# A change to a kernel

A Trainium2 kernel in raw Bass. Each change is traced through the code before it is run; then its result is given, and at the end why.

## The inputs

The reference program's inputs, by name, type and shape:

~~~text
L0_attn_x: float32 [2, 1024, 256]
L0_attn_W_in: float32 [1344, 256]
L0_attn_conv_w: float32 [768, 4]
L0_attn_dt_bias: float32 [64]
L0_attn_A_log: float32 [64]
L0_attn_D: float32 [64]
L0_attn_norm_w: float32 [512]
L0_attn_W_out: float32 [256, 512]
L0_ffn_w_gate: float32 [256, 8]
L0_ffn_w_gate_up: float32 [8, 256, 256]
L0_ffn_w_down: float32 [8, 128, 256]
L0_ffn_w_sh_gate_up: float32 [256, 1024]
L0_ffn_w_sh_down: float32 [512, 256]
L1_attn_w_qkv: float32 [768, 256]
L1_attn_b_qkv: float32 [768]
L1_attn_w_out: float32 [256, 256]
L1_attn_b_out: float32 [256]
L1_ffn_w1: float32 [1024, 256]
L1_ffn_b1: float32 [1024]
L1_ffn_w2: float32 [256, 1024]
L1_ffn_b2: float32 [256]
L2_attn_ln_scale: float32 [256]
L2_attn_ln_bias: float32 [256]
L2_attn_mix_k: float32 [256]
L2_attn_mix_v: float32 [256]
L2_attn_mix_r: float32 [256]
L2_attn_time_first: float32 [256]
L2_attn_time_decay: float32 [256]
L2_attn_Wk: float32 [256, 256]
L2_attn_Wv: float32 [256, 256]
L2_attn_Wr: float32 [256, 256]
L2_attn_Wo: float32 [256, 256]
L2_ffn_wq_gate: int32 [704, 256]
L2_ffn_s_gate: float32 [704]
L2_ffn_wq_up: int32 [704, 256]
L2_ffn_s_up: float32 [704]
L2_ffn_wq_down: int32 [256, 704]
L2_ffn_s_down: float32 [256]
L3_attn_ln1_g: float32 [256]
L3_attn_ln1_b: float32 [256]
L3_attn_ln2_g: float32 [256]
L3_attn_ln2_b: float32 [256]
L3_attn_tm_g: float32 [256]
L3_attn_tm_b: float32 [256]
L3_attn_time_decay: float32 [256]
L3_attn_time_first: float32 [256]
L3_attn_Wk: float32 [256, 256]
L3_attn_Wv: float32 [256, 256]
L3_attn_Wr: float32 [256, 256]
L3_attn_Wo: float32 [256, 256]
L3_attn_bo: float32 [256]
L3_attn_cm_g: float32 [256]
L3_attn_cm_b: float32 [256]
L3_attn_Wck: float32 [256, 1024]
L3_attn_Wcv: float32 [1024, 256]
L3_attn_Wcr: float32 [256, 256]
L3_ffn_router_weight: float32 [8, 256]
L3_ffn_router_bias: float32 [8]
L3_ffn_gate_up_proj: float32 [8, 256, 512]
L3_ffn_gate_up_proj_bias: float32 [8, 512]
L3_ffn_down_proj: float32 [8, 256, 256]
L3_ffn_down_proj_bias: float32 [8, 256]
~~~

## The kernel

This version passes the check below. Parts that the changes do not touch are left out, as marked.

~~~python
from contextlib import ExitStack
import concourse.bass as bass
from concourse import mybir
from concourse.alu_op_type import AluOpType as ALU
F32 = mybir.dt.float32
BF16 = mybir.dt.bfloat16
I32 = mybir.dt.int32
U32 = mybir.dt.uint32
ACT = mybir.ActivationFunctionType
AX = mybir.AxisListType
P = 128
BATCH, SEQ, DIM = 2, 1024, 256
TOKENS = BATCH * SEQ
TILES = TOKENS // P
GROUP = 512
GT = GROUP // P
HALVES = SEQ // GROUP
# ... lines 18 to 23 left out
SHARED = 4
# ... lines 25 to 47 left out
class Event:
    def __init__(self, sem, per, credit=0, base=0):
        self.sem, self.per, self.credit, self.base = sem, per, credit, base
    def grant(self, eng):
        eng.sem_inc(self.sem, self.credit)
    def done(self, trip, n=None):
        n = self.per - 1 if n is None else n
        return self.base + self.credit + trip * self.per + n + 1
    def room(self, trip, n=0):
        return self.base + trip * self.per + n + 1
# ... lines 58 to 63 left out
    def wait_filled(self, eng, trip, n):
        eng.wait_ge(self.filled.sem, self.filled.done(trip, n))
def spread(ap, axis, n):
    wide = ap.unsqueeze(axis)
    shape = list(wide.shape)
    shape[axis] = n
    return wide.broadcast_to(shape)
def layer0(nc, mem, ctx, io):
    sb, ps, sem = mem.scoped(ctx, "l0")
    BLK = 32
    NB = P // BLK
    PIECES, PH = 4, HEADS // 4
    x, ident, ones = mem.x, mem.ident, mem.ones
    col, row = mem.col, mem.l0_row
    w = mem.l0
    before = sb("before", [P, 1, P])
    after = sb("after", [P, P])
# ... lines 81 to 83 left out
    moments = sb("moments", [P, TILES, 2])
    rstd = sb("rstd", [P, TILES])
    xn = sb("xn", [P, GT, DIM])
# ... lines 87 to 119 left out
    turn = sb("turn", [P, NB, BLK])
# ... lines 121 to 130 left out
    bank = [ps(f"l0_b{i}", [P, GROUP]) for i in range(8)]
# ... lines 132 to 211 left out
        last = TOKENS // GROUP - 1
# ... lines 213 to 371 left out
    def _(act):
        act.wait_ge(mem.l0_row_ready, 16)
        nc.scalar.activation(exp_a[:, :], row("A_log"), ACT.Exp).then_inc(expa_ready.sem, 1)
        with act.Fori(0, BATCH) as b:
            with act.Fori(0, HALVES) as half:
# ... lines 377 to 395 left out
                def softplus():
# ... lines 397 to 402 left out
                    nc.scalar.activation(dta[:, :, :], dta[:, :, :], ACT.Ln, bias=1.0).then_inc(soft_ready.sem, 1)
# ... lines 404 to 440 left out
                def exps(c, k):
# ... lines 442 to 447 left out
                    nc.scalar.activation(e[:, k, :, :], part.rearrange("p i h -> p h i"),
                                         ACT.Exp, scale=-1.0).then_inc(e_ready.sem, 1)
# ... lines 450 to 470 left out
    def _(pool):
# ... lines 472 to 494 left out
        nc.gpsimd.tensor_tensor(rstd[:, :], moments[:, :, 1], mem.neg_half[:, :], ALU.pow).then_inc(rstd_ready.sem, 1)
# ... lines 496 to 500 left out
        with pool.Fori(0, BATCH) as b:
            with pool.Fori(0, HALVES) as half:
# ... lines 503 to 507 left out
                def differences(c):
                    pool.wait_ge(bc_landed, 16 * NB * (g * NCH + c + 1))
                    for k in range(PIECES):
                        heads = slice(k * PH, (k + 1) * PH)
                        nc.gpsimd.tensor_tensor(bc[:, :, heads], bc[:, :, heads], spread(lc[:, c, heads], 1, BLK),
                                                ALU.subtract).then_inc(dd_ready.sem, 1)
# ... lines 514 to 541 left out
    def _(dve):
        def down_add(g, n):
# ... lines 544 to 547 left out
            for i, t in enumerate(tiles):
                xt = x[:, g * GT + t, :]
                scale = comb[:, t, u - SHARED:u - SHARED + 1] if u >= SHARED else 1.0
# ... lines 551 to 577 left out
        dve.wait_ge(mem.x_ready, 16 * (TILES // GT))
# ... lines 579 to 584 left out
        nc.vector.tensor_scalar(moments[:, :, 1], moments[:, :, 1], 1e-5, None, ALU.add).then_inc(
# ... lines 586 to 758 left out
    def bank(self, job):
        return self.banks[:, self.place[job][0], :]
# ... lines 761 to 765 left out
    def wait_filled(self, eng, trip, job):
        b, n = self.place[job]
        eng.wait_ge(self.filled[b].sem, self.filled[b].done(trip, n))
# ... lines 769 to 773 left out
def layer1(nc, mem, ctx, io):
    sb, ps, sem = mem.scoped(ctx, "l1")
    x, ident, ones, col, row, w = mem.x, mem.ident, mem.ones, mem.col, mem.row, mem.l1
    stats = sb("stats", [P, TILES, 6])
    moments = sb("moments", [P, TILES, 2])
    rstd = sb("rstd", [P, TILES])
    xn = sb("xn", [P, GT, DIM])
# ... lines 781 to 817 left out
    jobs = Jobs(mem, banks, BATCH, order)
    moments_ready = Event(mem.moments_ready, 1, base=1)
    rstd_ready = Event(mem.rstd_ready, 1, base=1)
    xn_ready = Event(sem("l1_xn_ready"), HALVES)
    xnT_dve = Event(sem("l1_xnT_dve"), HALVES)
    xnT_act = Event(sem("l1_xnT_act"), HALVES)
    bias_added = Event(sem("l1_bias_added"), HALVES)
    q_ready = Event(sem("l1_q_ready"), DK * HALVES)
    v_ready = Event(sem("l1_v_ready"), 2 * HALVES)
    h_ready = Event(sem("l1_h_ready"), FFN_BLK * HALVES)
# ... lines 828 to 937 left out
    def _(act):
# ... lines 939 to 944 left out
        with act.Fori(0, BATCH) as b:
            for hf in range(HALVES):
# ... lines 947 to 950 left out
                for m in range(DK):
                    jobs.wait_filled(act, b, ("q", hf, m))
                    nc.scalar.activation(qT[:, m, half], jobs.bank(("q", hf, m)), ACT.Identity,
                                         bias=q_bias[:, m:m + 1]).then_inc(q_ready.sem, 1)
                    jobs.free(act.drain(), ("q", hf, m))
                for f in range(FFN_BLK):
                    jobs.wait_filled(act, b, ("f", hf, f))
                    nc.scalar.activation(hT[:, f, :], jobs.bank(("f", hf, f)), ACT.Gelu,
                                         bias=col("b1", f)).then_inc(h_ready.sem, 1)
                    jobs.free(act.drain(), ("f", hf, f))
            def turn(qt):
                jobs.wait_filled(act, b, ("t", qt, 1))
                if qt > 1:
                    jobs.wait_filled(act, b, ("o", qt - 2))
                nc.scalar.activation(pT[:, qt % 2, GT:, :],
                                     jobs.bank(("t", qt, 1)).rearrange("p (t q) -> p t q", t=GT),
                                     ACT.Copy).then_inc(pT_act.sem, 1)
                jobs.free(act.drain(), ("t", qt, 1))
# ... lines 969 to 983 left out
    def _(pool):
        pool.wait_ge(moments_ready.sem, moments_ready.done(0))
        nc.gpsimd.tensor_tensor(rstd[:, :], moments[:, :, 1], mem.neg_half[:, :], ALU.pow).then_inc(rstd_ready.sem, 1)
# ... lines 987 to 992 left out
        with pool.Fori(0, BATCH) as b:
            for hf in range(HALVES):
                pool.wait_ge(xn_ready.sem, xn_ready.done(b, hf))
                xg = x[:, bass.ds(b * HB_TILES + hf * GT, GT), :]
                nc.gpsimd.tensor_tensor(xg, xg, spread(bias_row[:, :], 1, GT), ALU.add).then_inc(bias_added.sem, 1)
# ... lines 998 to 1009 left out
    def _(dve):
# ... lines 1011 to 1017 left out
        nc.vector.tensor_scalar(moments[:, :, 1], moments[:, :, 1], 1e-5, None, ALU.add).then_inc(
# ... lines 1019 to 1043 left out
        with dve.Fori(0, BATCH) as b:
# ... lines 1045 to 1067 left out
            def turn(qt):
                jobs.wait_filled(dve, b, ("t", qt, 0))
                if qt > 1:
                    jobs.wait_filled(dve, b, ("o", qt - 2))
                nc.vector.tensor_copy(pT[:, qt % 2, 0:GT, :],
                                      jobs.bank(("t", qt, 0)).rearrange("p (t q) -> p t q", t=GT)).then_inc(
                    pT_dve.sem, 1)
                jobs.free(dve.drain(), ("t", qt, 0))
# ... lines 1076 to 1103 left out
def layer2(nc, mem, ctx, io):
    sb, ps, sem = mem.scoped(ctx, "l2")
    x, ident, ones, col, row, w = mem.x, mem.ident, mem.ones, mem.col, mem.row, mem.l2
    stats = sb("stats", [P, TILES, 6])
    moments = sb("moments", [P, TILES, 2])
    rstd = sb("rstd", [P, TILES])
    moments2 = sb("moments2", [P, GT, 2])
    rstd2 = sb("rstd2", [P, GT])
    xn = sb("xn", [P, GT, DIM])
# ... lines 1113 to 1116 left out
    x2 = part[:, :, :].rearrange("p a n -> p (a n)").rearrange("p (t d) -> p t d", t=GT)
# ... lines 1118 to 1141 left out
    jobs = Jobs(mem, banks, BATCH * HALVES, [(n, i % 8) for i, n in enumerate(names)])
# ... lines 1143 to 1161 left out
    def _(sp):
# ... lines 1163 to 1165 left out
        sp.dma_start(mem.slots_in.rearrange("(n p) d -> p n d", p=P),
                     spread(mem.zeros[:, :], 1, MOE_TILES)).then_inc(mem.cleared, 16)
    @block.tensor
    def _(pe):
        def mm(out, lhsT, rhs, start=True, stop=True):
            return nc.tensor.matmul(out, lhsT, rhs, start=start, stop=stop)
        def turn(g, name, src):
            for k in range(DK):
                jobs.wait_room(pe, g, (name, k))
                for t in range(GT):
                    last = nc.tensor.transpose(jobs.bank((name, k))[:, t * P:(t + 1) * P],
                                               src[:, t, k * P:(k + 1) * P], ident[:, :])
                jobs.fill(last, (name, k))
# ... lines 1179 to 1232 left out
    def _(act):
# ... lines 1234 to 1236 left out
        with act.Fori(0, BATCH) as b:
            with act.Fori(0, HALVES) as half:
                g = b * HALVES + half
                def silu(u):
# ... lines 1241 to 1243 left out
                    nc.scalar.activation(sg[0:rows, u % 2, :], jobs.bank(("g", u))[0:rows, :], ACT.Silu,
                                         scale=col("s_gate", u)[0:rows, :]).then_inc(silu_ready.sem, 1)
# ... lines 1246 to 1253 left out
                nc.scalar.activation(x2T[:, 1, 1:], jobs.bank(("x2T", 1)), ACT.Identity, bias=col("ln_bias", 1),
                                     scale=col("ln_scale", 1)).then_inc(xT_act.sem, 1)
                jobs.free(act.drain(), ("x2T", 1))
                silu(2)
                for name, dst in (("k", kk), ("v", vv)):
                    for n in range(DK):
                        jobs.wait_filled(act, g, (name, n))
                        nc.scalar.activation(dst[:, n, :], jobs.bank((name, n)), ACT.Copy).then_inc(kvr_ready.sem, 1)
                        jobs.free(act.drain(), (name, n))
                for n in range(DK):
                    jobs.wait_filled(act, g, ("r", n))
                    nc.scalar.activation(rr[:, n, :], jobs.bank(("r", n)), ACT.Sigmoid).then_inc(kvr_ready.sem, 1)
# ... lines 1266 to 1272 left out
    def _(pool):
        nc.gpsimd.memset(mem.zeros[:, :], 0.0).then_inc(mem.zeros_ready, 1)
        pool.wait_ge(moments_ready.sem, moments_ready.done(0))
        nc.gpsimd.tensor_tensor(rstd[:, :], moments[:, :, 1], mem.neg_half[:, :], ALU.pow).then_inc(rstd_ready.sem, 1)
        with pool.Fori(0, BATCH) as b:
            with pool.Fori(0, HALVES) as half:
# ... lines 1279 to 1283 left out
                nc.gpsimd.tensor_tensor(xg, xg, xn[:, :, :], ALU.add).then_inc(skip_added.sem, 1)
    @block.vector
    def _(dve):
# ... lines 1287 to 1295 left out
        nc.vector.tensor_scalar(moments[:, :, 1], moments[:, :, 1], 1e-5, None, ALU.add).then_inc(
# ... lines 1297 to 1304 left out
        with dve.Fori(0, BATCH) as b:
# ... lines 1306 to 1310 left out
            with dve.Fori(0, HALVES) as half:
# ... lines 1312 to 1381 left out
                nc.vector.tensor_tensor(c2[:, :, :], kk[:, :, :], pmax[:, :, 1:], ALU.subtract).then_inc(
# ... lines 1383 to 1387 left out
                for k in range(DK):
                    nc.vector.scalar_tensor_tensor(out=e2[:, k, :], in0=kk[:, k, :], scalar=col("time_first", k),
                                                   in1=q[:, k, :], op0=ALU.add, op1=ALU.subtract)
                dve.drain().then_inc(arg_ready.sem, 1)
                nc.vector.tensor_tensor(e1[:, :, :], pmax[:, :, 0:GROUP], q[:, :, :], ALU.subtract).then_inc(
# ... lines 1393 to 1424 left out
L3_EPS = 1e-12
# ... lines 1426 to 1428 left out
CM_BLK = 8
GROUPS = TOKENS // GROUP
TOP_K = 2
MOE_TILES = (TOP_K * TOKENS - N_EXP) // P + N_EXP
def moe_slot(i):
# ... lines 1434 to 1438 left out
    if i + 1 < MOE_TILES:
        steps.append(("tx", i + 1))
# ... lines 1441 to 1445 left out
def layer3(nc, mem, ctx, io, out):
    sb, ps, sem = mem.scoped(ctx, "l3")
    x, ident, ones, col, row, w = mem.x, mem.ident, mem.ones, mem.col, mem.row, mem.l3
    stats = sb("stats", [P, GT, 6])
    moments = sb("moments", [P, GT, 2])
    rstd = sb("rstd", [P, GT])
    xn = sb("xn", [P, TILES, DIM])
    tmp = sb("tmp", [P, GT, DIM])
# ... lines 1454 to 1459 left out
    x2 = sb("x2", [P, GT, DIM])
    xcT = sb("xcT", [P, DK, 1 + GROUP])
    rc = sb("rc", [P, GT, DIM])
# ... lines 1463 to 1465 left out
    vm = sb("vm", [P, HALVES, DK])
# ... lines 1467 to 1469 left out
    kcT = mem.region_c[:, 0:CM_BLK * GROUP].rearrange("p (a n) -> p a n", a=CM_BLK)
    rT = mem.region_c[:, CM_BLK * GROUP:CM_BLK * GROUP + DK * SEQ].rearrange("p (a n) -> p a n", a=DK)
    lg = sb("lg", [P, TILES, N_EXP])
    rank = sb("rank", [P, TILES, N_EXP])
    chosen = sb("chosen", [P, TILES, N_EXP])
    first = sb("first", [P, TILES, N_EXP])
    early = x2[:, :, :].rearrange("p t d -> p (t d)")
    prior = early[:, 0:P]
    total, upto, restart = [early[:, i * P:(i + 1) * P].rearrange("p (e t) -> p e t", e=N_EXP) for i in range(1, 4)]
    steps128 = sb("steps128", [P, TILES])
# ... lines 1480 to 1482 left out
    slot_f = sb("slot_f", [P, TOP_K, TILES])
    slot_u = sb("slot_u", [P, TOP_K, TILES], U32)
    owner = sb("owner", [P, MOE_TILES], I32)
    share = sb("share", [P, TOP_K, TILES])
# ... lines 1487 to 1490 left out
    hT = [mem.region_c[:, CM_BLK * GROUP + DK * SEQ:CM_BLK * GROUP + DK * SEQ + DIM].rearrange("p (k t) -> p k t", k=DK),
# ... lines 1492 to 1499 left out
    ones_b = sb("ones_b", [3, P], BF16)
    flat = xnT[:, :, :].rearrange("p a n -> p (a n)").rearrange("p (a d) -> p a d", d=DIM)
    got = [flat[:, i, :] for i in range(4)] + [dead[:, i, :] for i in range(4)]
    PAIRS = len(got) // TOP_K
# ... lines 1504 to 1524 stand in the diff
            names += [("xnT", n, k) for k in range(DK)]
        elif step == "route":
            names += [("route", n)]
        elif step == "dispatch":
            names += ["counts"]
        elif step == "turn_l":
            names += [("xl", n, k) for k in range(DK)]
        elif step == "mix":
            names += [("v", n, k) for k in range(DK)] + [("r", n, k) for k in range(DK)]
        elif step in ("tx", "gu", "th", "dn"):
            names += [(step, n)]
        elif step == "time_row":
            names += [("time_row", n)]
        elif step == "turn":
            names += [("to", n, t) for t in range(GT // 2)]
        elif step == "turn_c":
            names += [("xc", n, k) for k in range(DK)]
        elif step == "kc":
            names += [("rc", n, t) for t in range(GT // 2)] + [("kc", n, f) for f in range(CM_BLK)]
        elif step == "vc":
            names += [("vc", n, t) for t in range(GT // 2)]
# ... lines 1546 to 1557 stand in the diff
    turns = [(step, n) for step, n in PLAN if step in ("turn_x", "turn_l", "turn_c")]
    turned_at = {step: i for i, step in enumerate(turns)}
    turned_dve = Event(sem("l3_turned_dve"), len(turns))
    turned_act = Event(sem("l3_turned_act"), len(turns))
    mix_ready = Event(sem("l3_mix_ready"), GROUPS, credit=1)
    ranked = Event(sem("l3_ranked"), GROUPS)
# ... lines 1564 to 1576 left out
    oe_ready = Event(sem("l3_oe_ready"), MOE_TILES)
    oe_out = [sem(f"l3_oe_out{i}") for i in range(2)]
    added = Event(sem("l3_added"), TILES)
    out_written = sem("out_written")
# ... lines 1581 to 1588 stand in the diff
    def _(sp):
        sp.dma_start(bias_f[:, :], io["l3_bias"]).then_inc(bias_moved, 16)
        sp.wait_ge(bias_split, 1)
        for i in range(3):
# ... lines 1593 to 1599 left out
        sp.wait_ge(scattered, 16 * TOP_K * TILES)
        for i in range(3):
            load(i)
        for i in range(MOE_TILES + 2):
            if i + 3 < MOE_TILES:
                jobs.wait_filled(sp, 0, ("tx", i))
# ... lines 1606 to 1611 left out
        for g in range(GROUPS):
            sp.wait_ge(added.sem, added.done(0, (g + 1) * GT - 1))
            sp.dma_start(out_d[g], x[:, g * GT:(g + 1) * GT, :]).then_inc(out_written, 16)
        sp.wait_ge(out_written, 16 * GROUPS)
    @block.tensor
    def _(pe):
        def mm(out, lhsT, rhs, start=True, stop=True):
            return nc.tensor.matmul(out, lhsT, rhs, start=start, stop=stop)
        def turn_all(name, g, src, t0):
            for k in range(DK):
                jobs.wait_room(pe, 0, (name, g, k))
                for t in range(GT):
                    last = nc.tensor.transpose(jobs.bank((name, g, k))[:, t * P:(t + 1) * P],
                                               src[:, t0 + t, k * P:(k + 1) * P], ident[:, :])
                jobs.fill(last, (name, g, k))
        def turn_x(g):
            pe.wait_ge(normed_ready.sem, normed_ready.done(0, normed_at["nx", g]))
            turn_all("xnT", g, xn, g * GT)
        def route(g):
            pe.wait_ge(turned_dve.sem, turned_dve.done(0, turned_at["turn_x", g]))
            pe.wait_ge(turned_act.sem, turned_act.done(0, turned_at["turn_x", g]))
            jobs.wait_room(pe, 0, ("route", g))
            for t in range(GT):
                for k in range(DK):
                    last = mm(jobs.bank(("route", g))[:, N_EXP * t:N_EXP * (t + 1)], xnT[:, k, t * P:(t + 1) * P],
                              w.router[:, k, :], k == 0, k == DK - 1)
            jobs.fill(last, ("route", g))
        def dispatch(_):
            pe.wait_ge(consts_ready, 1)
            pe.wait_ge(ranked.sem, ranked.done(0, GROUPS - 1))
# ... lines 1642 to 1645 left out
        def tx(i):
            pe.wait_ge(xg_landed[i % 3], 16 * (i // 3 + 1))
            jobs.wait_room(pe, 0, ("tx", i))
            for k in range(DK):
                last = nc.tensor.transpose(jobs.bank(("tx", i))[:, k * P:(k + 1) * P], xg[i % 3][:, k * P:(k + 1) * P],
                                           ident[:, :])
            jobs.fill(last, ("tx", i))
# ... lines 1653 to 1683 left out
        def turn_l(g):
            pe.wait_ge(normed_ready.sem, normed_ready.done(0, normed_at["nm", g]))
            turn_all("xl", g, tmp, 0)
        def mix(g):
            pe.wait_ge(turned_dve.sem, turned_dve.done(0, turned_at["turn_l", g]))
            pe.wait_ge(turned_act.sem, turned_act.done(0, turned_at["turn_l", g]))
            for name, m, src in (("v", w.v, xlT[:, :, 1:]), ("r", w.r, mixT)):
                if name == "r":
                    pe.wait_ge(mix_ready.sem, mix_ready.done(0, g))
                for n in range(DK):
                    jobs.wait_room(pe, 0, (name, g, n))
                    for k in range(DK):
                        last = mm(jobs.bank((name, g, n)), m[:, k, n * P:(n + 1) * P], src[:, k, :],
                                  k == 0, k == DK - 1)
                    jobs.fill(last, (name, g, n))
        def time_row(b):
            pe.wait_ge(vmix_ready.sem, vmix_ready.done(0, b))
            jobs.wait_room(pe, 0, ("time_row", b))
            for n in range(DK):
                for k in range(DK):
                    last = mm(jobs.bank(("time_row", b))[:, n:n + 1], w.o[:, k, n * P:(n + 1) * P], vmix[:, k:k + 1],
                              k == 0, k == DK - 1)
            jobs.fill(last, ("time_row", b))
        def turn(g):
            pe.wait_ge(to_ready.sem, to_ready.done(0, g))
            for t in range(GT // 2):
                jobs.wait_room(pe, 0, ("to", g, t))
                for i in range(2):
                    for k in range(DK):
                        at = (2 * t + i) * P
                        last = nc.tensor.transpose(
                            jobs.bank(("to", g, t))[:, i * DIM + k * P:i * DIM + (k + 1) * P],
                            toT[:, k, at:at + P], ident[:, :])
                jobs.fill(last, ("to", g, t))
        def turn_c(g):
            pe.wait_ge(normed_ready.sem, normed_ready.done(0, normed_at["nc", g]))
            turn_all("xc", g, tmp, 0)
        def channel_in(g):
            pe.wait_ge(turned_dve.sem, turned_dve.done(0, turned_at["turn_c", g]))
            pe.wait_ge(turned_act.sem, turned_act.done(0, turned_at["turn_c", g]))
            for t in range(GT // 2):
                jobs.wait_room(pe, 0, ("rc", g, t))
                for i in range(2):
                    at = 1 + (2 * t + i) * P
                    for k in range(DK):
                        last = mm(jobs.bank(("rc", g, t))[:, i * DIM:(i + 1) * DIM], xcT[:, k, at:at + P],
                                  w.cr[:, k, :], k == 0, k == DK - 1)
                jobs.fill(last, ("rc", g, t))
            for f in range(CM_BLK):
                jobs.wait_room(pe, 0, ("kc", g, f))
                for k in range(DK):
                    last = mm(jobs.bank(("kc", g, f)), w.ck[:, k, f * P:(f + 1) * P], xcT[:, k, 0:GROUP],
                              k == 0, k == DK - 1)
                jobs.fill(last, ("kc", g, f))
        def channel_out(g):
            pe.wait_ge(kc_ready.sem, kc_ready.done(0, (g + 1) * CM_BLK - 1))
            for t in range(GT // 2):
                jobs.wait_room(pe, 0, ("vc", g, t))
                for i in range(2):
                    at = (2 * t + i) * P
                    for f in range(CM_BLK):
                        last = mm(jobs.bank(("vc", g, t))[:, i * DIM:(i + 1) * DIM], kcT[:, f, at:at + P],
                                  w.cv[:, f, :], f == 0, f == CM_BLK - 1)
                jobs.fill(last, ("vc", g, t))
        parts = {"turn_x": turn_x, "route": route, "dispatch": dispatch, "tx": tx, "gu": gu, "th": th, "dn": dn,
                 "turn_l": turn_l, "mix": mix, "time_row": time_row, "turn": turn, "turn_c": turn_c,
                 "kc": channel_in, "vc": channel_out}
        pe.wait_ge(w.sem, 16 * w.loads)
        for step, n in PLAN:
            if step in parts:
                parts[step](n)
    @block.scalar
    def _(act):
        def turn_x(g):
            jobs.wait_filled(act, 0, ("xnT", g, 1))
            if g > 0:
                jobs.wait_filled(act, 0, ("route", g - 1))
            nc.scalar.activation(xnT[:, 1, :], jobs.bank(("xnT", g, 1)), ACT.Copy).then_inc(turned_act.sem, 1)
            jobs.free(act.drain(), ("xnT", g, 1))
        def decays(_):
            act.wait_ge(consts_ready, 1)
            steps = toT[:, :, :].rearrange("p a n -> p (a n)")
            for k in range(DK):
                nc.scalar.activation(dec[:, k, :], steps, ACT.Exp, scale=col("l3_time_decay", k))
            act.drain().then_inc(dec_then_exp, 1)
        def weights(_):
            act.wait_ge(ranked.sem, ranked.done(0, GROUPS - 1))
            nc.scalar.activation(lg[:, :, :], lg[:, :, :], ACT.Exp).then_inc(dec_then_exp, 1)
        def turn_l(g):
            jobs.wait_filled(act, 0, ("xl", g, 1))
            act.wait_ge(mix_ready.sem, mix_ready.room(0, g))
            nc.scalar.activation(xlT[:, 1, 1:], jobs.bank(("xl", g, 1)), ACT.Identity, bias=col("tm_b", 1),
                                 scale=col("tm_g", 1)).then_inc(turned_act.sem, 1)
            jobs.free(act.drain(), ("xl", g, 1))
        def mix(g):
            hf = g % HALVES
            half = slice(hf * GROUP, (hf + 1) * GROUP)
            for n in range(DK):
                jobs.wait_filled(act, 0, ("r", g, n))
                nc.scalar.activation(rT[:, n, half], jobs.bank(("r", g, n)), ACT.Sigmoid)
                jobs.free(act.drain(), ("r", g, n))
        def tx(i):
            jobs.wait_filled(act, 0, ("tx", i))
            if i >= 2:
                jobs.wait_filled(act, 0, ("gu", i - 2))
            nc.scalar.activation(xgT[i % 2].rearrange("p k t -> p (k t)"), jobs.bank(("tx", i))[:, 0:DIM],
                                 ACT.Copy).then_inc(xgT_ready.sem, 1)
            jobs.free(act.drain(), ("tx", i))
        def gu(i):
            act.wait_ge(g_ready.sem, g_ready.done(0, i))
            nc.scalar.activation(s_[:, :], g_[:, i % 2, :], ACT.Sigmoid, scale=ALPHA).then_inc(s_ready.sem, 1)
# ... lines 1795 to 1809 left out
        def scale(g):
            hf = g % HALVES
            act.wait_ge(u_row_ready.sem, u_row_ready.done(0, g // HALVES))
            if g > 0:
                jobs.wait_filled(act, 0, ("to", g - 1, GT // 2 - 1))
            for k in range(DK):
                last = nc.scalar.activation(toT[:, k, :], rT[:, k, hf * GROUP:(hf + 1) * GROUP], ACT.Copy,
                                            scale=ucol[:, k:k + 1])
            last.then_inc(to_ready.sem, 1)
            act.drain()
        def turn_c(g):
            jobs.wait_filled(act, 0, ("xc", g, 1))
            nc.scalar.activation(xcT[:, 1, 1:], jobs.bank(("xc", g, 1)), ACT.Identity, bias=col("cm_b", 1),
                                 scale=col("cm_g", 1)).then_inc(turned_act.sem, 1)
            jobs.free(act.drain(), ("xc", g, 1))
        def channel_in(g):
# ... lines 1826 to 1836 stand in the diff
        for step, n in PLAN:
            if step in parts:
                parts[step](n)
    @block.gpsimd
    def _(pool):
        def consts(_):
# ... lines 1843 to 1847 left out
            nc.gpsimd.iota(steps128[:, :], pattern=[[P, TILES]], base=0, channel_multiplier=0,
# ... lines 1849 to 1854 left out
            nc.gpsimd.affine_select(out=restart[:, :, :], in_=restart[:, :, :], compare_op=ALU.is_gt, fill=0.0,
                                    base=0, pattern=[[0, N_EXP], [1, TILES]], channel_multiplier=0)
            pool.drain().then_inc(consts_ready, 1)
        def power(step):
            def one(g):
                n = norm_at[step, g]
                pool.wait_ge(moments_ready.sem, moments_ready.done(0, n))
# ... lines 1862 to 1891 stand in the diff
                    pool.wait_ge(oe_out[i], 16 * ((MOE_TILES - i + 1) // 2))
                pool.wait_ge(h_ready.sem, h_ready.done(0))
            if t >= PAIRS:
                pool.wait_ge(added.sem, added.done(0, t - PAIRS))
            for i in range(TOP_K):
# ... lines 1897 to 1910 stand in the diff
            for t in range(GT):
                nc.vector.bn_aggr(moments[:, t, :], stats[:, t, :])
# ... lines 1913 to 1922 stand in the diff
                      1e-5).then_inc(normed_ready.sem, 1)
        def turn_x(g):
            jobs.wait_filled(dve, 0, ("xnT", g, 0))
            nc.vector.tensor_copy(xnT[:, 0, :], jobs.bank(("xnT", g, 0))).then_inc(turned_dve.sem, 1)
            jobs.free(dve.drain(), ("xnT", g, 0))
        def route(g):
            tiles = slice(g * GT, (g + 1) * GT)
            l4 = lg[:, tiles, :]
            jobs.wait_filled(dve, 0, ("route", g))
            last = nc.vector.tensor_tensor(l4, jobs.bank(("route", g))[:, 0:GT * N_EXP].rearrange(
                "p (t e) -> p t e", e=N_EXP), spread(row("router_bias"), 1, GT), ALU.add)
            jobs.free(last, ("route", g))
            dve.drain()
            nc.vector.tensor_reduce(lmax[:, :], l4, AX.X, ALU.max)
            a, c = spread(l4, 2, N_EXP), spread(l4, 3, N_EXP)
# ... lines 1938 to 1940 left out
            nc.vector.tensor_tensor(l4, l4, spread(lmax[:, :], 2, N_EXP), ALU.subtract)
            nc.vector.tensor_tensor(eq[:, :, :, :], eq[:, :, :, :], spread(mem.lower[:, :, :], 1, GT), ALU.mult)
# ... lines 1943 to 1950 left out
        def dispatch(_):
# ... lines 1952 to 1962 left out
            fill = junk[:, 0:N_EXP * TILES].rearrange("p (e t) -> p e t", e=N_EXP)
            nc.vector.tensor_tensor(fill, spread(upto[:, :, TILES - 1], 2, TILES), spread(steps128[:, :], 1, N_EXP),
                                    ALU.is_gt)
            dve.drain()
            nc.vector.tensor_tensor(upto[:, :, :], upto[:, :, :], total[:, :, :], ALU.subtract)
# ... lines 1968 to 1974 left out
            nc.vector.tensor_tensor(used[:, :], used_upto[:, :], used[:, :], ALU.subtract)
            nc.vector.tensor_tensor(past, spread(used_upto[:, :], 1, MOE_TILES), spread(tile_no[:, :], 2, N_EXP),
                                    ALU.is_le)
            dve.drain()
            nc.vector.scalar_tensor_tensor(out=upto[:, :, :], in0=spread(used[:, :], 2, TILES), scalar=float(P),
# ... lines 1980 to 1988 left out
            nc.vector.tensor_tensor(chosen[:, :, :], chosen[:, :, :], first[:, :, :], ALU.subtract)
# ... lines 1990 to 1998 left out
        def weights(_):
# ... lines 2000 to 2011 left out
        def bias(_):
            dve.wait_ge(bias_moved, 16)
            for i in range(3):
                nc.vector.tensor_copy(bias_p[:, i, :], bias_f[:, :])
                if i < 2:
                    dve.drain()
                    nc.vector.tensor_tensor(bias_f[:, :], bias_f[:, :], bias_p[:, i, :], ALU.subtract)
# ... lines 2019 to 2028 left out
        def activate(i):
            dve.wait_ge(s_ready.sem, s_ready.done(0, i))
            nc.vector.tensor_tensor(g_[:, i % 2, :], g_[:, i % 2, :], s_[:, :], ALU.mult)
            dve.drain()
            nc.vector.scalar_tensor_tensor(out=u_[:, i % 2, :], in0=u_[:, i % 2, :], scalar=1.0, in1=g_[:, i % 2, :],
# ... lines 2034 to 2043 stand in the diff
            jobs.wait_filled(dve, 0, ("xl", g, 0))
            if g % HALVES == 0:
                nc.vector.memset(xlT[:, :, 0:1], 0.0)
            nc.vector.tensor_scalar(xlT[:, 0, 1:], jobs.bank(("xl", g, 0)), col("tm_g", 0), col("tm_b", 0),
                                    ALU.mult, ALU.add).then_inc(turned_dve.sem, 1)
            jobs.free(dve.drain(), ("xl", g, 0))
            dve.wait_ge(turned_act.sem, turned_act.done(0, turned_at["turn_l", g]))
# ... lines 2051 to 2058 left out
        def mix(g):
            hf = g % HALVES
# ... lines 2061 to 2070 left out
        def time_row(b):
            nc.vector.tensor_tensor(vmix[:, :], vm[:, 0, :], vm[:, 1, :], ALU.add).then_inc(vmix_ready.sem, 1)
            if b > 0:
                dve.wait_ge(to_ready.sem, to_ready.done(0, b * HALVES - 1))
            jobs.wait_filled(dve, 0, ("time_row", b))
            bo = COL_AT["bo"]
            nc.vector.tensor_tensor(ucol[:, :], jobs.bank(("time_row", b))[:, 0:DK], mem.cols[:, bo:bo + DK],
                                    ALU.add).then_inc(u_row_ready.sem, 1)
            jobs.free(dve.drain(), ("time_row", b))
        def turn(g):
            for t in range(GT // 2):
                jobs.wait_filled(dve, 0, ("to", g, t))
                t0 = g * GT + 2 * t
                last = nc.vector.tensor_tensor(x2[:, 2 * t:2 * t + 2, :], xn[:, t0:t0 + 2, :],
# ... lines 2085 to 2096 stand in the diff
            jobs.wait_filled(dve, 0, ("xc", g, 0))
            if g == 0:
                nc.vector.memset(xcT[:, :, 0:1], 0.0)
            nc.vector.tensor_scalar(xcT[:, 0, 1:], jobs.bank(("xc", g, 0)), col("cm_g", 0), col("cm_b", 0),
# ... lines 2101 to 2111 stand in the diff
                jobs.free(last, ("vc", g, t))
            dve.drain()
            nc.vector.tensor_tensor(xg4, xg4, rc[:, :, :], ALU.add)
            if g % HALVES == 0:
                nc.vector.tensor_copy(xcT[:, :, 0:1], xcT[:, :, GROUP:])
            else:
                nc.vector.memset(xcT[:, :, 0:1], 0.0)
            dve.drain()
        def add(t):
            dve.wait_ge(fetched[t % PAIRS], 16 * TOP_K * (t // PAIRS + 1))
            for i in range(TOP_K):
                last = nc.vector.scalar_tensor_tensor(out=x[:, t, :], in0=got[TOP_K * (t % PAIRS) + i],
                                                      scalar=share[:, i, t:t + 1], in1=x[:, t, :],
                                                      op0=ALU.mult, op1=ALU.add)
                if i + 1 < TOP_K:
                    dve.drain()
# ... lines 2128 to 2134 stand in the diff
        nc.vector.tensor_scalar(keep[:, :], mem.cols[:, tf:tf + DK], -1.0, 1.0, ALU.mult, ALU.add)
        dve.wait_ge(mem.row_ready, 16)
        for step, n in PLAN:
            if step in parts:
                parts[step](n)
# ... lines 2140 to 2148 left out
class Memory(Named):
# ... lines 2150 to 2157 left out
        def sem(name):
            return self.ctx.enter_context(nc.semaphore(name))
        return sb, ps, sem
    def after_l0(self):
        sb, _, sem = self.scoped(self.ctx, "mid")
# ... lines 2163 to 2173 left out
        w.sem = sem("w_l2")
# ... lines 2175 to 2178 left out
        w.sem, w.loads = sem("w_l3"), 9
# ... lines 2180 to 2186 left out
        w.ck = take(DK, CM_BLK * P)
        w.cv = take(CM_BLK, DIM)
# ... lines 2189 to 2215 left out
    def row(self, name):
        at = ROW_AT[name]
        return self.rows[:, at:at + dict(ROWS)[name]]
def start_up(nc, mem, ctx, io):
    sb, _, sem = mem.scoped(mem.ctx, "all")
    mem.x = sb("x", [P, TILES, DIM])
    mem.ident = sb("ident", [P, P])
    mem.ones = sb("ones", [P, P])
    mem.neg_half = sb("neg_half", [P, TILES])
# ... lines 2225 to 2250 left out
    l1.sem = sem("w_l1")
# ... lines 2252 to 2301 left out
def lay_out(v):
# ... lines 2303 to 2313 left out
    parts = {
# ... lines 2315 to 2362 left out
~~~

## The check

Each version is built for the chip and then run in the instruction-level simulator with its race detector on. The run must end, and the outputs must be finite and agree with the reference within bounds. A version can fail by a data race, a semaphore race, a deadlock, NaN or inf, wrong values, a read of memory that it has not written, or a refusal by the build. The simulator fills memory that was never written with NaN and refuses most reads of bytes that still belong to an earlier tile.

## Change 1, to the kernel above

~~~diff
--- before.py
+++ after.py
@@ -1504,21 +1504,21 @@
     bias_d = nc.dram_tensor("l3_bias_rows", (3, N_EXP * (2 * I_BLK * P + DIM)), BF16).ap()
     n_gu = N_EXP * 2 * I_BLK * P
     banks = ps("l3_banks", [P, 8, GROUP])
-    PLAN = [("nx", 0), ("nx", 1), ("consts", 0), ("turn_x", 0), ("route", 0), ("nx", 2), ("turn_x", 1), ("route", 1),
-            ("nx", 3), ("turn_x", 2), ("route", 2), ("turn_x", 3), ("route", 3), ("dispatch", 0),
-            ("nl", 0), ("scatter", 0), ("nm", 0), ("turn_l", 0), ("mix", 0), ("scatter", 1),
-            ("nl", 1), ("scatter", 2), ("nm", 1), ("turn_l", 1), ("mix", 1), ("scatter", 3), ("weights", 0),
-            ("bias", 0), ("tx", 0)]
-    beside = {0: [("time_row", 0), ("scale", 0)], 1: [("turn", 0)], 3: [("nc", 0)], 4: [("turn_c", 0)],
-              5: [("kc", 0), ("scale", 1)], 7: [("turn", 1)], 8: [("vc", 0)], 9: [("nc", 1)], 10: [("turn_c", 1)],
-              11: [("kc", 1)], 12: [("nl", 2)], 13: [("nm", 2)], 14: [("vc", 1)], 15: [("turn_l", 2)],
-              16: [("mix", 2)], 17: [("nl", 3)], 18: [("nm", 3)], 19: [("turn_l", 3)], 20: [("mix", 3)],
-              21: [("time_row", 1), ("scale", 2)], 22: [("turn", 2)], 24: [("nc", 2)], 26: [("turn_c", 2), ("scale", 3)],
-              28: [("turn", 3)], 30: [("kc", 2)], 31: [("nc", 3)], 34: [("vc", 2)], 36: [("turn_c", 3)]}
+    PLAN = [("nx", 0), ("nx", 1), ("consts", 0), ("turn_x", 0), ("nx", 2), ("route", 0), ("turn_x", 1), ("bias", 0),
+            ("nx", 3), ("route", 1), ("turn_x", 2), ("nl", 0), ("route", 2), ("turn_x", 3), ("nm", 0), ("route", 3),
+            ("dispatch", 0), ("scatter", 0), ("turn_l", 0), ("nl", 1), ("mix", 0), ("scatter", 1), ("nm", 1),
+            ("turn_l", 1), ("scatter", 2), ("scatter", 3), ("weights", 0), ("mix", 1), ("scatter", 4), ("scatter", 5),
+            ("time_row", 0), ("scale", 0), ("scatter", 6), ("turn", 0), ("scatter", 7), ("nc", 0), ("tx", 0)]
+    beside = {0: [("turn_c", 0)], 1: [("kc", 0), ("scale", 1)], 3: [("turn", 1)], 4: [("vc", 0)], 5: [("nc", 1)],
+              6: [("turn_c", 1)], 7: [("kc", 1)], 8: [("nl", 2)], 9: [("nm", 2)], 10: [("vc", 1)], 11: [("turn_l", 2)],
+              12: [("mix", 2)], 13: [("nl", 3)], 14: [("nm", 3)], 15: [("turn_l", 3)], 16: [("mix", 3)],
+              17: [("time_row", 1), ("scale", 2)], 18: [("turn", 2)], 20: [("nc", 2)], 22: [("turn_c", 2), ("scale", 3)],
+              24: [("turn", 3)], 26: [("nc", 3)]}
     for i in range(MOE_TILES + 2):
         PLAN += moe_slot(i) + beside.get(i, [])
-    PLAN += [("kc", 3)] + [("fetch", t) for t in range(TILES)]
-    PLAN += [("add", t) for t in range(12)] + [("vc", 3)] + [("add", t) for t in range(12, TILES)]
+    PLAN += [("fetch", t) for t in range(TILES)] + [("kc", 2)] + [("add", t) for t in range(2)]
+    PLAN += [("vc", 2), ("turn_c", 3)] + [("add", t) for t in range(2, 6)] + [("kc", 3)]
+    PLAN += [("add", t) for t in range(6, 12)] + [("vc", 3)] + [("add", t) for t in range(12, TILES)]
     names = []
     for step, n in PLAN:
         if step == "turn_x":
@@ -1546,12 +1546,8 @@
     jobs = Jobs(mem, banks, 1, [(n, i % 8) for i, n in enumerate(names)])
     norm_steps = [(step, n) for step, n in PLAN if step in ("nx", "nl", "nm", "turn", "nc")]
     norm_at = {step: i for i, step in enumerate(norm_steps)}
-    affine_steps = [(step, n) for step, n in PLAN if step in ("nl", "turn")]
-    affine_at = {step: i for i, step in enumerate(affine_steps)}
     moments_ready = Event(mem.moments_ready, len(norm_steps), base=3)
     rstd_ready = Event(mem.rstd_ready, len(norm_steps), base=3)
-    plain_ready = Event(sem("l3_plain_ready"), len(affine_steps))
-    affine_done = Event(sem("l3_affine_done"), len(affine_steps))
     normed = [(step, n) for step, n in PLAN if step in ("nx", "nm", "nc")]
     normed_at = {step: i for i, step in enumerate(normed)}
     normed_ready = Event(sem("l3_normed_ready"), len(normed))
@@ -1581,8 +1577,8 @@
     vmix_ready = Event(sem("l3_vmix_ready"), BATCH)
     u_row_ready = Event(sem("l3_u_row_ready"), BATCH)
     to_ready = Event(sem("l3_to_ready"), GROUPS)
-    per_cm = GT // 2 + CM_BLK
-    cm_ready = Event(sem("l3_cm_ready"), GROUPS * per_cm)
+    rc_ready = Event(sem("l3_rc_ready"), GROUPS * GT // 2)
+    relu_ready = Event(sem("l3_relu_ready"), GROUPS * CM_BLK)
     kc_ready = Event(sem("l3_kc_ready"), GROUPS * CM_BLK)
     block = ctx.enter_context(nc.Block())
     @block.sync
@@ -1826,11 +1822,13 @@
             for t in range(GT // 2):
                 jobs.wait_filled(act, 0, ("rc", g, t))
                 nc.scalar.activation(rc[:, 2 * t:2 * t + 2, :].rearrange("p t d -> p (t d)"),
-                                     jobs.bank(("rc", g, t)), ACT.Sigmoid).then_inc(cm_ready.sem, 1)
+                                     jobs.bank(("rc", g, t)), ACT.Sigmoid).then_inc(rc_ready.sem, 1)
                 jobs.free(act.drain(), ("rc", g, t))
+            if g > 0:
+                jobs.wait_filled(act, 0, ("vc", g - 1, GT // 2 - 1))
             for f in range(CM_BLK):
                 jobs.wait_filled(act, 0, ("kc", g, f))
-                nc.scalar.activation(kcT[:, f, :], jobs.bank(("kc", g, f)), ACT.Relu).then_inc(cm_ready.sem, 1)
+                nc.scalar.activation(kcT[:, f, :], jobs.bank(("kc", g, f)), ACT.Relu).then_inc(relu_ready.sem, 1)
                 jobs.free(act.drain(), ("kc", g, f))
         parts = {"turn_x": turn_x, "dispatch": decays, "weights": weights, "turn_l": turn_l, "mix": mix,
                  "tx": tx, "gu": gu, "th": th, "dn": dn, "scale": scale, "turn_c": turn_c, "kc": channel_in}
@@ -1862,30 +1860,14 @@
                 nc.gpsimd.tensor_tensor(rstd[:, :], moments[:, :, 1], mem.neg_half[:, 0:GT], ALU.pow).then_inc(
                     rstd_ready.sem, 1)
             return one
-        def affine(n, gain, shift):
-            pool.wait_ge(plain_ready.sem, plain_ready.done(0, n))
-            nc.gpsimd.tensor_tensor(tmp[:, :, :], tmp[:, :, :], spread(row(gain), 1, GT), ALU.mult)
-            pool.drain()
-            nc.gpsimd.tensor_tensor(tmp[:, :, :], tmp[:, :, :], spread(row(shift), 1, GT), ALU.add).then_inc(
-                affine_done.sem, 1)
-        def norm_l(g):
-            power("nl")(g)
-            affine(affine_at["nl", g], "ln1_g", "ln1_b")
-        def turn(g):
-            power("turn")(g)
-            affine(affine_at["turn", g], "ln2_g", "ln2_b")
         def scatter(g):
             if g == 0:
                 pool.wait_ge(slots_ready, 1)
                 pool.wait_ge(mem.cleared, 16)
-            for t in range(g * GT, (g + 1) * GT):
+            for t in range(2 * g, 2 * g + 2):
                 for i in range(TOP_K):
                     nc.gpsimd.indirect_dma_start(mem.slots_in, bass.IndirectOffsetOnAxis(slot_u[:, i, t:t + 1], 0),
                                                  xn[:, t, :], None).then_inc(scattered, 16)
-        def channel_in(g):
-            for f in range(CM_BLK):
-                pool.wait_ge(cm_ready.sem, cm_ready.done(0, g * per_cm + GT // 2 + f))
-                nc.gpsimd.tensor_tensor(kcT[:, f, :], kcT[:, f, :], kcT[:, f, :], ALU.mult).then_inc(kc_ready.sem, 1)
         def fetch(t):
             if t == 0:
                 for i in range(2):
@@ -1897,14 +1879,14 @@
                 nc.gpsimd.indirect_dma_start(got[TOP_K * (t % PAIRS) + i], None, mem.slots_out,
                                              bass.IndirectOffsetOnAxis(slot_u[:, i, t:t + 1], 0)).then_inc(
                     fetched[t % PAIRS], 16)
-        parts = {"consts": consts, "nx": power("nx"), "nl": norm_l, "nm": power("nm"), "turn": turn,
-                 "nc": power("nc"), "scatter": scatter, "kc": channel_in, "fetch": fetch}
+        parts = {"consts": consts, "nx": power("nx"), "nl": power("nl"), "nm": power("nm"),
+                 "turn": power("turn"), "nc": power("nc"), "scatter": scatter, "fetch": fetch}
         for step, n in PLAN:
             if step in parts:
                 parts[step](n)
     @block.vector
     def _(dve):
-        def normalise(n, src, dst, eps):
+        def normalise(n, src, dst, eps, gain=None, shift=None):
             for t in range(GT):
                 nc.vector.bn_stats(stats[:, t, :], src(t))
             dve.drain()
@@ -1913,10 +1895,19 @@
             dve.drain()
             nc.vector.tensor_scalar(moments[:, :, 1], moments[:, :, 1], eps, None, ALU.add).then_inc(
                 moments_ready.sem, 1)
+            if gain:
+                for t in range(GT):
+                    nc.vector.scalar_tensor_tensor(out=dst(t), in0=src(t), scalar=moments[:, t, 0:1], in1=row(gain),
+                                                   op0=ALU.subtract, op1=ALU.mult)
+                dve.drain()
             dve.wait_ge(rstd_ready.sem, rstd_ready.done(0, n))
             for t in range(GT):
-                last = nc.vector.tensor_scalar(dst(t), src(t), moments[:, t, 0:1], rstd[:, t:t + 1],
-                                               ALU.subtract, ALU.mult)
+                if gain:
+                    last = nc.vector.scalar_tensor_tensor(out=dst(t), in0=dst(t), scalar=rstd[:, t:t + 1],
+                                                          in1=row(shift), op0=ALU.mult, op1=ALU.add)
+                else:
+                    last = nc.vector.tensor_scalar(dst(t), src(t), moments[:, t, 0:1], rstd[:, t:t + 1],
+                                                   ALU.subtract, ALU.mult)
             return last
         def norm_x(g):
             normalise(norm_at["nx", g], lambda t: x[:, g * GT + t, :], lambda t: xn[:, g * GT + t, :],
@@ -2034,10 +2025,10 @@
                                            op0=ALU.add, op1=ALU.mult).then_inc(h_ready.sem, 1)
             dve.drain()
         def norm_l(g):
-            normalise(norm_at["nl", g], lambda t: xn[:, g * GT + t, :], lambda t: tmp[:, t, :], L3_EPS).then_inc(
-                plain_ready.sem, 1)
+            normalise(norm_at["nl", g], lambda t: xn[:, g * GT + t, :], lambda t: tmp[:, t, :], L3_EPS,
+                      "ln1_g", "ln1_b")
+            dve.drain()
         def norm_m(g):
-            dve.wait_ge(affine_done.sem, affine_done.done(0, affine_at["nl", g]))
             normalise(norm_at["nm", g], lambda t: tmp[:, t, :], lambda t: tmp[:, t, :], L3_EPS).then_inc(
                 normed_ready.sem, 1)
         def turn_l(g):
@@ -2085,12 +2076,11 @@
                                                jobs.bank(("to", g, t)).rearrange("p (t d) -> p t d", t=2), ALU.add)
                 jobs.free(last, ("to", g, t))
             dve.drain()
-            normalise(norm_at["turn", g], lambda t: x2[:, t, :], lambda t: tmp[:, t, :], L3_EPS).then_inc(
-                plain_ready.sem, 1)
+            normalise(norm_at["turn", g], lambda t: x2[:, t, :], lambda t: tmp[:, t, :], L3_EPS, "ln2_g", "ln2_b")
+            dve.drain()
         def norm_c(g):
             xg4 = x[:, g * GT:(g + 1) * GT, :]
             nc.vector.tensor_tensor(xg4, xg4, x2[:, :, :], ALU.add)
-            dve.wait_ge(affine_done.sem, affine_done.done(0, affine_at["turn", g]))
             normalise(norm_at["nc", g], lambda t: tmp[:, t, :], lambda t: tmp[:, t, :], L3_EPS).then_inc(
                 normed_ready.sem, 1)
         def turn_c(g):
@@ -2101,11 +2091,15 @@
                                     ALU.mult, ALU.add).then_inc(turned_dve.sem, 1)
             jobs.free(dve.drain(), ("xc", g, 0))
             jobs.wait_filled(dve, 0, ("xc", g, 1))
+        def channel_in(g):
+            for f in range(CM_BLK):
+                dve.wait_ge(relu_ready.sem, relu_ready.done(0, g * CM_BLK + f))
+                nc.vector.tensor_tensor(kcT[:, f, :], kcT[:, f, :], kcT[:, f, :], ALU.mult).then_inc(kc_ready.sem, 1)
         def channel_out(g):
             xg4 = x[:, g * GT:(g + 1) * GT, :]
             for t in range(GT // 2):
                 jobs.wait_filled(dve, 0, ("vc", g, t))
-                dve.wait_ge(cm_ready.sem, cm_ready.done(0, g * per_cm + t))
+                dve.wait_ge(rc_ready.sem, rc_ready.done(0, g * GT // 2 + t))
                 rt = rc[:, 2 * t:2 * t + 2, :]
                 last = nc.vector.tensor_tensor(rt, rt, jobs.bank(("vc", g, t)).rearrange("p (t d) -> p t d", t=2),
                                                ALU.mult)
@@ -2128,7 +2122,7 @@
             last.then_inc(added.sem, 1)
         parts = {"nx": norm_x, "turn_x": turn_x, "route": route, "dispatch": dispatch, "weights": weights,
                  "bias": bias, "gu": gu, "act": activate, "nl": norm_l, "nm": norm_m, "turn_l": turn_l, "mix": mix,
-                 "time_row": time_row, "turn": turn, "nc": norm_c, "turn_c": turn_c, "vc": channel_out, "add": add}
+                 "time_row": time_row, "turn": turn, "nc": norm_c, "turn_c": turn_c, "kc": channel_in, "vc": channel_out, "add": add}
         jobs.grant(dve)
         mix_ready.grant(dve)
         tf = COL_AT["l3_time_first"]
~~~

### Trace

1. The diff, hunk by hunk.
- H1: PLAN and `beside` are reordered. `scatter` now has 8 steps; ("bias",0) moves ahead of ("dispatch",0); ("turn",0) and ("nc",0) move ahead of ("tx",0); ("kc",2), ("vc",2), ("turn_c",3), ("kc",3) move behind the fetches. Bank numbers `i % 8` follow the new order.
- H2: `affine_steps`, `plain_ready`, `affine_done` go.
- H3: `cm_ready` splits into `rc_ready` (8 counts) and `relu_ready` (32 counts).
- H4: ACT `channel_in` uses them and waits on ("vc", g-1, 1) before it writes `kcT`.
- H5: Pool loses `affine`, `norm_l`, `turn`, `channel_in`; `scatter(g)` covers tiles 2g, 2g+1.
- H6: Pool `parts` follows.
- H7, H8: DVE `normalise` gains `gain`, `shift`, with two `scalar_tensor_tensor` passes on `dst`.
- H9, H10: `norm_l` and `turn` pass the rows and drain; `norm_m`, `norm_c` lose the `affine_done` wait.
- H11: DVE `channel_in` squares `kcT`; `channel_out` waits on `rc_ready`.
- H12: DVE `parts` gains "kc".

2. Counts. Scatter: 8 steps × 2 tiles × TOP_K 2 × 16 = 512, and SP waits for `16 * TOP_K * TILES` = 512. `rc_ready.done(0, g * GT // 2 + t)` is 2g+t+1: 1, 2 for g=0, and 7, 8 for g=3; ACT alone increments twice per group. `relu_ready.done(0, 8g+f)` runs 1 to 32, ACT alone. `kc_ready` now has DVE as its only incrementer, and PE waits for 8, 16, 24, 32. Each of nl, nm, turn, nc, turn_c, kc, vc, scale appears for g = 0 to 3. The counts agree.

3. Arithmetic of H8. Pass one gives (src − mean)·gain, pass two multiplies by rstd and adds shift, which equals the old result. All operands are full-partition SBUF on DVE, and `dve.wait_ge(mem.row_ready, 16)` precedes PLAN. Pass one reads `moments[:, t, 0:1]`, written by `bn_aggr` before a drain; the preceding `tensor_scalar` touches column 1 only. A drain separates the passes, and another ends `norm_l` and `turn`. In `norm_c`, `bn_stats` on `tmp` follows the add on `x`, `x2`, with no shared bytes.

4. Does `nl` or `turn` overwrite `tmp` while PE transposes it? The `gain` pass writes `tmp` with no wait of its own.
- ("nm",0) → ("turn_l",0) → ("nl",1): DVE `turn_l` waits for `turned_act`, which ACT raises after ("xl",0,1) is filled.
- ("turn_l",1) → ("turn",0): the same wait closes it.
- ("nc",0) → ("turn_c",0) at slot 0 → ("turn",1) at slot 3: DVE `turn_c` ends with `jobs.wait_filled(dve, 0, ("xc", g, 1))`.
- ("nc",2) slot 20, ("turn_c",2) slot 22, ("turn",3) slot 24: closed likewise.
- ("nc",3) at slot 26 is read by ("turn_c",3) in the tail, and nothing writes `tmp` between.

5. `moments` and `rstd` against Pool. DVE waits for `rstd_ready.done(0, n)` in every `normalise`, so Pool's read of `moments` ends before the next `bn_aggr`. Pool's next `rstd` write waits on `moments_ready`, raised after two drains behind the last `rstd` reader.

6. `x2` aliases `early` (`prior`, `total`, `upto`, `restart`). ("turn",0) writes `x2` on DVE after ("dispatch",0), whose DVE part uses `total`, `upto` and `restart`; it also waits on ("to",0,t), which PE fills after its own `dispatch`. `toT` is read by ACT `decays`, then written by ("scale",0) on ACT after a drain.

7. `kcT`. ACT writes group g after ("vc", g-1, 1) is filled, so PE's reads have ended; those matmuls waited for all DVE squares of g−1. The squares wait on `relu_ready`, and PE waits on `kc_ready`. The new wait is satisfiable: ("vc",g-1) precedes ("kc",g) in PLAN for g = 1, 2, 3.

8. `rc`. ACT writes `rc` for group g after ("rc",g,t) is filled; DVE `channel_out(g-1)` reads `rc` in `xg4 + rc`. PE `channel_in(g)` waits on `turned_dve` for ("turn_c",g), raised on DVE by an instruction behind `channel_out(g-1)` and its drain: ("vc",0) slot 4 precedes ("turn_c",1) slot 6; ("vc",1) slot 10 precedes ("turn_c",2); ("vc",2) precedes ("turn_c",3). Closed.

9. `xcT`. PE `channel_in(g)` reads `xcT[:, k, 0:GROUP]` for both k; ACT `turn_c(g+1)` writes `xcT[:, 1, 1:]` after ("xc",g+1,1) is filled, which PE issues after those matmuls. The Trainium skill, "TensorE: Matmul & The Clock Gate", states that matmuls start and end in program order, so those reads are over. DVE `channel_out(g)` also touches `xcT`: for even g, `tensor_copy(xcT[:, :, 0:1], xcT[:, :, GROUP:])` reads column 512 of both k, including k=1, which ACT `turn_c(g+1)` writes.

10. What orders that copy before ACT `turn_c(g+1)`? ACT waits only on ("xc",g+1,1) filled. PE `turn_c(g+1)` waits on `normed_ready` for ("nc",g+1), and on bank room.
- g=0: ("vc",0) slot 4, ("nc",1) slot 5, ("turn_c",1) slot 6. `normed_ready` is raised on DVE after the copy and its drain. Closed.
- g=2: ("nc",3) runs at slot 26, long before ("vc",2). The passing order also had ("nc",3) at 31 before ("vc",2) at 34, but ("turn_c",3) came at 36, with MoE jobs between. The new order is ("vc",2), ("turn_c",3) adjacent.

11. Can bank room close g=2? The last jobs in `names` order are ("rc",2,0..1), ("kc",2,0..7), ("vc",2,0..1), ("xc",3,0), ("xc",3,1). Call ("rc",2,0) index j. Then the kc jobs are j+2 to j+9, vc j+10 and j+11, xc j+12 and j+13. The bank of ("xc",3,1) was last held by j+5 = ("kc",2,3), and that of ("xc",3,0) by ("kc",2,2); ACT frees both in `channel_in(2)`. PE therefore fills ("xc",3,1) straight after ("vc",2,1), waiting on nothing from DVE `channel_out(2)`. ACT's previous step is `channel_in(2)`; it has no "add" or "vc" part. So ACT's write `xcT[:, 1, 1:]`, columns 1 to 512, has no order with DVE's read of `xcT[:, 1, 512]`. DVE reaches that copy only after two `add` steps that wait on fetch DMAs, two multiplies, a drain and an add. ACT is likely to write first, and the carried column would then be group 3's last token instead of group 2's. This is a data race on SBUF.

12. Fetch and add. PAIRS = 4; Pool `fetch(t)` waits on `added.done(0, t-4)`, and Pool has no step after the fetches. The DVE steps between adds depend on PE and ACT only, so no cycle forms. `add(8..11)` follows ("vc",2) and `add(12..15)` follows ("vc",3) on DVE. `got` uses `xnT`, last read in ("route",3), and `dead`, whose definition is left out.

13. Early ("bias",0). It waits on `bias_moved`, SP's first DMA. Where `bias_f` and `bias_p` live is left out, as are PE `dispatch`, `gu`, `dn` and part of DVE `dispatch`; no claim is made on them.

14. Weighing. Counts, operands and the chains on `tmp`, `kcT`, `rc` close on printed lines. The pair in step 11 is unordered on every schedule and rests on printed lines alone. Wrong values could follow, but the race detector meets the pair before outputs are compared. The forecast is a data race on `xcT[:, 1, 512]` between DVE `channel_out(2)` and ACT `turn_c(3)`.

Verdict before the run: it fails with a data race (chance of passing: 7 in 100).

### Result

The version failed with a data race.

~~~text
RaceCondition: Single-core race (core 0)
READ(l3_xcT) without proper synchronization with prior op WRITE(l3_xcT) which is Activation instruction #745, but this READ is only synchronized with Activation instructions through #744.
Prior Instruction I-8596 : ACT Activation wait:S[psum_filled6]>=59 out=[dt.float32@l3_xcT_set+514:[[1026, 128], [1, 512]]] in=[dt.float32@l3_banks_set+3072:[[4096, 128], [1, 512]], dt.float32@all_cols_set+83:[[86, 128], [1, 1]], dt.float32@all_cols_set+81:[[86, 128], [1, 1]], 0] func=ActivationFunctionType.Identity  update:S[l3_turned_act]++1
Current Instruction I-10000 : DVE TensorCopy out=[dt.float32@l3_xcT_set:[[1026, 128], [513, 2]]] in=[dt.float32@l3_xcT_set+512:[[1026, 128], [513, 2]]] 
~~~

## Trying a fix

Step 11 found this fault: ACT instruction #745, the `l3_turned_act` write of `xcT[:, 1, 1:]` in `turn_c(3)`, is unordered against I-10000, the DVE copy in `channel_out(2)`. ACT needs a wait on DVE's own `turn_c`, which follows that copy's drain, for every group.

~~~diff
--- before.py
+++ after.py
@@ -1816,4 +1816,5 @@
         def turn_c(g):
             jobs.wait_filled(act, 0, ("xc", g, 1))
+            act.wait_ge(turned_dve.sem, turned_dve.done(0, turned_at["turn_c", g]))
             nc.scalar.activation(xcT[:, 1, 1:], jobs.bank(("xc", g, 1)), ACT.Identity, bias=col("cm_b", 1),
                                  scale=col("cm_g", 1)).then_inc(turned_act.sem, 1)
~~~

DVE raises `turned_dve` for ("turn_c",3) after `channel_out(2)` and its drain, so ACT's write follows the copy. No count changes. DVE raises it before waiting on ("xc",g,1), which PE fills without ACT's `turn_c(g)`, so no cycle forms. The tail after this point, `kc` 3, `vc` 3 and the later adds, was hardly exercised, and the left-out definition of `dead` could hide an alias; that is the main risk. Chance of passing: 88 in 100.

The patched version passed the check.

The run confirms that the added wait orders ACT's write behind DVE's copy and that the rest of the schedule passes; it was not run on a chip. The patch cures the fault and keeps the reordering. Its wait stands in all four groups, though only `turn_c(3)` needs it. It gives up the overlap of ACT's half of `turn_c` with DVE's.

## Why change 1 failed

The rule is in the Trainium skill, "Trainium Architecture — The Big Picture": engines run in parallel and only semaphores order them. The same two lines, with no wait of their own between them, stand in the passing kernel. There MoE steps lay between ("vc",2) and ("turn_c",3), and their waits, such as ACT's on `g_ready`, likely gave the order (partly left out). A chip could carry group 3's last token into column 0 for k=1 (not run).

The trace in hindsight. Step 11 decided it, after step 10 showed that ("nc",3) comes before ("vc",2), as in the passing order, and that ("turn_c",3) now follows ("vc",2) directly. Step 11's indices recount.

One phrase of step 11 is false: the jobs it lists are not the last in `names`, since the twelve jobs of ("kc",3) and ("vc",3) follow them. Its bank count does not depend on that. Step 1 numbers twelve hunks where the diff has eleven: its H6 and H7 are parts of one hunk. Nothing rests on the numbering.

Step 10's "with MoE jobs between" leaned on the partly left-out `moe_slot`. Steps 12 and 13 left `dead`, `bias_f` and `bias_p` open. The patched version keeps the early ("bias",0) and the new fetch order, so the simulator found no fault there, which settles nothing for the chip. The wrong carried column that the trace foresaw was never seen, because the race stopped the run.

To carry over. When a shared plan is reordered in raw Bass, take each buffer that one engine reads late and another overwrites in the next group, and follow the writer's waits back to an increment that comes after the read. An order that held through steps lying in between can go when the two steps become adjacent.
